# A change to a kernel

A Trainium2 kernel in raw Bass. Each change is traced through the code before it is run; then its result is given, and at the end why.

## The inputs

The reference program's inputs, by name, type and shape:

~~~text
x: float32 [3125, 128]
src: int32 [53125]
dst: int32 [53125]
edge_weight: float32 [53125]
L0_gnn_Wl: float32 [4, 128, 128]
L0_gnn_bl: float32 [4, 128]
L0_gnn_Wr: float32 [4, 128, 128]
L0_gnn_ln_w: float32 [4, 128]
L0_gnn_ln_b: float32 [4, 128]
L1_gnn_W: float32 [128, 128]
L1_gnn_b: float32 [128]
L2_gnn_Wq: float32 [128, 128]
L2_gnn_Wk: float32 [128, 128]
L2_gnn_Wv: float32 [128, 128]
L2_gnn_Wo: float32 [128, 128]
L2_gnn_bo: float32 [128]
L2_gnn_bn1_g: float32 [128]
L2_gnn_bn1_b: float32 [128]
L2_gnn_bn2_g: float32 [128]
L2_gnn_bn2_b: float32 [128]
L2_gnn_W1: float32 [128, 256]
L2_gnn_b1: float32 [256]
L2_gnn_W2: float32 [256, 128]
L2_gnn_b2: float32 [128]
L3_gnn_W: float32 [128, 128]
L3_gnn_b: float32 [128]
~~~

## The kernel

This version passes the check below. Parts that the changes do not touch are left out, as marked.

~~~python
import numpy as np
import concourse.bass as bass
from concourse import mybir
from contextlib import ExitStack, contextmanager
fp32, fp16, bf16, i32 = mybir.dt.float32, mybir.dt.float16, mybir.dt.bfloat16, mybir.dt.int32
ALU = mybir.AluOpType
ACT = mybir.ActivationFunctionType
AX = mybir.AxisListType
N, E, C = 3125, 53125, 128
HEADS, HD = 8, 16
TILE = 125
NT = N // TILE
LANES = 128
CH = -(-E // LANES)
# ... lines 15 to 37 left out
GRP = 4
NG = CH // GRP
VW = C + HEADS
# ... lines 41 to 43 left out
def group_tiles(g):
    first, last = g * GRP * LANES, (g + 1) * GRP * LANES
# ... lines 46 to 48 left out
GTILES = [group_tiles(g) for g in range(NG)]
assert max(len(ts) for ts in GTILES) <= 2
FIRST_OF = [min(g for g in range(NG) if t in GTILES[g]) for t in range(NT)]
LAST_OF = [max(g for g in range(NG) if t in GTILES[g]) for t in range(NT)]
# ... lines 53 to 79 left out
def load_registers(nc, engine, row, hi, in_range=None):
    _, vals = nc.values_load_multi_w_load_instructions(row, engines=[engine], min_val=0, max_val=hi,
                                                       skip_runtime_bounds_check_because=in_range)
    return vals
def build(nc, x, src, dst, Wl, bl, Wr, ln_w, ln_b, W1g, b1g, Wq, Wk, Wv, Wo, bo, bn1_g, bn1_b,
          bn2_g, bn2_b, W1, b1, W2, b2, W3g, b3g, out):
    ET = mybir.EngineType
    V, S, G, T = nc.vector, nc.scalar, nc.gpsimd, nc.tensor
# ... lines 88 to 95 left out
    q_d = dram("q_d", (N, 2 * C), fp16)
    counts_d = dram("counts_d", (TILE, (NT - SPILL) * N), fp16)
    ctx = ExitStack()
    with ctx:
# ... lines 100 to 103 left out
        ps = [ctx.enter_context(nc.psum_tensor(f"bank{i}", [128, 512], fp32)) for i in range(8)]
# ... lines 105 to 112 left out
        parts_all = [sb(f"parts{i}", [128, NT, 2, C], fp16) for i in range(2)]
# ... lines 114 to 129 left out
        kcol = carve_early([LANES, NW], fp16)
        slcol = carve_early([LANES, NW], fp16)
        oh_key = [carve_early([LANES, WKEYS, BATCH], fp16) for _ in range(OHR)]
        oh_sl = [carve_early([LANES, TILE, BATCH], fp16) for _ in range(OHR)]
        iota_kp = carve_early([LANES, WKEYS, BATCH], fp16)
        iota_tp = carve_early([LANES, TILE, BATCH], fp16)
        early_general = early_at[0]
        iota_t = carve_early([LANES, TILE], fp16)
        s1 = ExitStack()
        with s1:
# ... lines 140 to 146 left out
            ended = t("ended", [ROWS, ROWG, NW], fp16)
            iota_w = t("iota_w", [128, NW], fp16)
# ... lines 149 to 152 left out
            ones_h = t("ones_h0", [128, 8], fp16)
            zeros_h = t("zeros_h0", [1, 128], fp16)
# ... lines 155 to 160 left out
            glim = t("glim", [LANES, 2, NG], fp32)
# ... lines 162 to 219 left out
            with nc.Block() as block:
                @block.sync
                def _(sp):
# ... lines 223 to 238 left out
                def _(act):
                    load_rows(act, src_rows, src, src_in)
                    act.wait_ge(warm_ready, 1)
                    S.copy(warm[:, 0:1], warm[:, 1:2])
# ... lines 243 to 250 left out
                    act.dma_start(lnw_all[:, :, :].rearrange("p l c -> p (l c)"),
                                  ln_w.rearrange("l c -> (l c)").unsqueeze(0).to_broadcast([128, 4 * C])).then_inc(w_in, 16)
                    act.dma_start(lnb_all[:, :, :].rearrange("p l c -> p (l c)"),
                                  ln_b.rearrange("l c -> (l c)").unsqueeze(0).to_broadcast([128, 4 * C])).then_inc(w_in, 16)
                    act.wait_ge(edges_t, 1)
                    S.copy(dstN[:, 0:CH], ps[4][:, 0:CH]).then_inc(dstN_ready, 1)
                    for j in range(3):
                        k = min(4, 10 - 4 * j)
                        act.wait_ge(wt_done, j + 1)
                        S.copy(WT[:, 4 * j:4 * j + k, :].rearrange("p w c -> p (w c)"), ps[j][:, 0:k * C]).then_inc(wt_copied, 1)
                    act.wait_ge(alpha_ready, 1)
                    act.wait_ge(x_in, 32)
                    S.activation(parts[0][:, :, 0, :], xf[:, :, :], ACT.Identity, scale=alpha[0:TILE, 0:1])
                @block.gpsimd
                def _(pool):
# ... lines 266 to 273 left out
                    for t_ in range(NT):
                        for side, of in ((0, [g for g in range(NG) if GTILES[g][0] == t_]),
                                         (1, [g for g in range(NG) if GTILES[g][-1] == t_])):
# ... lines 277 to 291 left out
                def _(dve):
# ... lines 293 to 323 left out
                    by_group = lambda tile: tile.rearrange("p (g k) -> p g k", k=GRP)
                    lim = lambda side: glim[:, side, :].unsqueeze(2).to_broadcast([LANES, NG, GRP])
# ... lines 326 to 390 left out
                def _(pe):
                    pe.wait_ge(setup_step, SETUP_CONSTS)
                    T.matmul(ps[3][0:TILE, 0:8], zeros_h[0:1, 0:TILE], zeros_h[0:1, 0:8], start=True, stop=False, skip_group_check=True)
                    for g in range(ROWG):
                        pe.wait_ge(ended_ready, g + 1)
                        for j in range(WBLK):
                            last = T.matmul(ps[3][0:TILE, j:j + 1], ended[:, g, j * TILE:(j + 1) * TILE], ones_h[0:ROWS, 0:1],
# ... lines 398 to 400 left out
                    for p, rows in ((4, dst_rf), (5, src_rf)):
                        for g in range(ROWG):
                            last = T.transpose(ps[p][:, g * ROWS:(g + 1) * ROWS], rows[:, g, :], ident[0:ROWS, 0:ROWS])
                        last.then_inc(edges_t, 1)
                    pe.wait_ge(w_in, 16 * 6)
                    for j in range(3):
                        for k in range(min(4, 10 - 4 * j)):
                            last = T.transpose(ps[j][:, k * C:(k + 1) * C], w_raw[:, 4 * j + k, :], ident[:, :])
                        last.then_inc(wt_done, 1)
                    for j in range(WBLK):
                        pe.wait_ge(sel_ready, j + 1)
                        bank = ps[6][:, j * TILE:(j + 1) * TILE] if j < WBLK - 1 else ps[7][:, 0:TILE]
                        T.transpose(bank, sel[:, j, :], ident[0:TILE, 0:TILE]).then_inc(sel_turned, 1)
                    pe.wait_ge(edge_ok_ready, 1)
                    T.matmul(ps[3][:, 8:10], ones[:, :], edge_ok[:, 4:6], start=True, stop=True, skip_group_check=True
                             ).then_inc(edge_ok_summed, 1)
        counts_all = sb("counts_all", [128, NT * N + 3], fp16)
        counts = counts_all[0:TILE, 0:NT * N].rearrange("p (s d) -> p s d", s=NT)
        s2 = ExitStack()
        with s2:
            t = lambda name, shape, dt: sb(name, shape, dt, s2)
            ones_h = t("ones_h", [LANES, 128], fp16)
            minus_h = t("minus_h", [LANES, 128], fp16)
            past = t("past", [LANES, WN + 1, NW], fp16)
            keyN = t("keyN", [LANES, CHP], fp32)
            slN = t("slN", [LANES, CHP], fp32)
            iota_k = t("iota_k", [LANES, GKEYS], fp16)
# ... lines 428 to 430 left out
            zeros = t("zeros", [LANES, TILE], fp16)
            gen_sl = t("gen_sl", [LANES, BK, TILE + 1], fp16)
# ... lines 433 to 465 left out
            with nc.Block() as block:
                @block.sync
                def _(sp):
# ... lines 469 to 472 left out
                def _(pool):
# ... lines 474 to 478 left out
                def _(dve):
# ... lines 480 to 487 left out
                    with dve.If(general <= 0):
                        for n in range(NBATCH):
# ... lines 490 to 492 left out
                            V.tensor_tensor(oh_key[slot][:, :, 0:k], iota_kp[:, :, 0:k],
                                            kcol[:, cols].unsqueeze(1).to_broadcast([LANES, WKEYS, k]), ALU.is_equal)
                            V.tensor_tensor(oh_sl[slot][:, :, 0:k], iota_tp[:, :, 0:k],
                                            slcol[:, cols].unsqueeze(1).to_broadcast([LANES, TILE, k]), ALU.is_equal).then_inc(oh_ready, 1)
# ... lines 497 to 526 left out
                def _(pe):
                    pe.wait_ge(ones_ready, 2)
                    def degree_piece(j):
# ... lines 530 to 534 left out
                        T.matmul(o, ones_h[:, :], past[:, d, cols], start=True, stop=False)
                        T.matmul(o, minus_h[:, :], past[:, d + 1, cols], start=False, stop=True).then_inc(deg_done, 1)
                    def degrees(b):
# ... lines 538 to 540 left out
                        for s in range(NT):
                            last = T.matmul(ps[4 + b % 2][:, 0:w], ones_h[0:TILE, :], counts[:, s, b * BLK:b * BLK + w],
                                            start=(s == 0), stop=(s == NT - 1))
                        last.then_inc(deg_done, 1)
                    def window(w, slot):
                        a, b = banks(slot)
                        pe.wait_ge(window_free, w + 1)
                        for o in (a, b):
                            T.matmul(o, zeros[:, :], iota_k[:, 0:o.shape[1]], start=True, stop=False, skip_group_check=True)
                        with pe.Fori(0, GSTEPS) as i:
                            n = w * GSTEPS + i
                            for k in range(BK):
                                pe.wait_ge(pair_ready, n * BK + k + 2)
                                T.matmul(a, gen_sl[:, k, 0:TILE], gen_key[:, k, 0:GHALF], start=False, stop=False,
                                         skip_group_check=True)
                                T.matmul(b, gen_sl[:, k, 0:TILE], gen_key[:, k, GHALF:GKEYS], start=False,
                                         stop=False, skip_group_check=True).then_inc(pair_free, 1)
                        for o in (a, b):
                            last = T.matmul(o[:, 0:2], zeros[:, :], iota_k[:, 0:2], start=False, stop=True, skip_group_check=True)
                        last.then_inc(window_done, 1)
                    general = not_all_hit(ET.PE)
                    with pe.If(general <= 0):
                        for n in range(NBATCH):
# ... lines 564 to 566 left out
                            for i in range(in_batch(n)):
                                last = T.matmul(ps[n % 4][0:TILE, i * WKEYS:(i + 1) * WKEYS], oh_sl[n % OHR][:, :, i],
# ... lines 569 to 583 left out
                def _(act):
                    act.sem_inc(window_free, 2)
                    def take_degrees(b):
# ... lines 587 to 589 left out
                        S.copy(inv_deg[:, b * BLK:b * BLK + w], ps[4 + b % 2][:, 0:w]).then_inc(deg_copied, 1)
                    def take_piece(j):
# ... lines 592 to 594 left out
                        S.copy(inv_deg[:, 0:N].rearrange("p (w d) -> p d w", d=WN)[:, d, cols],
                               ps[4 + j % 2][:, 0:cols.stop - cols.start]).then_inc(deg_copied, 1)
                    def evacuate(w, slot):
# ... lines 598 to 600 left out
                        S.copy(counts[:, 0:SA, cols], a.rearrange("p (s d) -> p s d", d=GWN))
                        S.copy(counts[:, SA:NT, cols], b.rearrange("p (s d) -> p s d", d=GWN)).then_inc(window_free, 1)
                    general = not_all_hit(ET.Activation)
                    with act.If(general <= 0):
                        for n in range(NBATCH):
                            act.wait_ge(batch_done, n + 1)
                            k, at0 = in_batch(n), n * BATCH * WN
                            S.copy(counts[:, :, at0:at0 + k * WN].rearrange("p s (w d) -> p s w d", d=WN),
# ... lines 609 to 691 left out
        def layers(ls):
            sl = ExitStack()
            with sl:
                t = lambda name, shape, dt: sb(name, shape, dt, sl)
                tag = f"_{ls[0]}"
# ... lines 697 to 727 left out
                with nc.Block() as block:
                    @block.tensor
                    def _(pe):
                        def sums(l, b, nt, p, sources=range(NT)):
# ... lines 732 to 734 left out
                            for s in sources:
# ... lines 736 to 739 left out
                                for part in range(2):
                                    last = T.matmul(agg_ps[p][:, 0:w], pin[:, s, part, :], counts[:, s, bass.ds(b * BLK, w)],
# ... lines 742 to 745 left out
                            if W_SELF[l] is not None:
                                wait_before_last(pe, "xt_copied", l, b)
                                for j in range(nt):
                                    for part in range(2):
                                        last = T.matmul(xt_ps[p][:, j * TILE:(j + 1) * TILE], pin[:, b * q + j, part, :],
                                                        ident_a[0:TILE, min(l, 4), :], start=(part == 0), stop=(part == 1))
                                last.then_inc(w_S("xt_done"), 1)
                        def project(l, b, nt, p):
# ... lines 754 to 756 left out
                            if own:
                                pe.wait_ge(bias_step, BIAS_STEPS * (ls.index(l) + 1))
                                T.matmul(y_ps[p][0:TILE, 0:nt * C], ones3[:, :],
# ... lines 760 to 762 left out
                            for j in range(nt):
                                y = y_ps[p][0:TILE, j * C:(j + 1) * C]
                                cols = slice(j * TILE, (j + 1) * TILE)
                                if own:
                                    T.matmul(y, xt_sb[:, cols], wt[:, 1, :], start=False, stop=False, skip_group_check=True)
                                last = T.matmul(y, agg_sb[:, cols], wt[:, 0, :], start=not own, stop=True, skip_group_check=own)
                            last.then_inc(w_S("y_done"), 1)
                        def turn_out(b, nt):
# ... lines 771 to 774 left out
                            for j in range(nt):
                                for part in range(2):
                                    last = T.matmul(xt_ps[b % 2][:, j * TILE:(j + 1) * TILE], parts[1][:, b * q + j, part, :],
                                                    ident_a[0:TILE, 4, :], start=(part == 0), stop=(part == 1))
                            last.then_inc(x2_turned, 1)
                        def project_and_turn(l, b, nt, p):
                            project(l, b, nt, p)
                            if KINDS[l] == "message":
                                if b == 1:
                                    pe.wait_ge(ones_b_ready, 1)
                                    pe.wait_ge(reach_ready, 1)
                                    T.matmul(ps[6][:, 0:2 * C], ones_b, reach_w.rearrange("p w c -> p (w c)"),
# ... lines 787 to 799 left out
                    def _(act):
                        def take_own(l, b, nt, p):
                            if W_SELF[l] is not None:
# ... lines 803 to 805 left out
                                S.copy(xt_sb[:, 0:w], xt_ps[p][:, 0:w]).then_inc(w_S("xt_copied"), 1)
                        def finish(l, b, nt, p):
# ... lines 808 to 810 left out
                            def std_of(k):
                                act.wait_ge(w_S("stats_ready"), at("stats_ready", l, b, k))
                                S.activation(std[:, 0:nt], mv[:, 0:nt, 1], ACT.Sqrt, bias=eps_t[0:TILE, 0:1]).then_inc(w_S("std_ready"), 1)
                            if kind == "sage":
                                std_of(1)
                                act.wait_ge(w_S("z_ready"), at("z_ready", l, b, 1))
                                S.activation(pout[:, tiles, 0, :], z_, ACT.Relu, scale=alpha[0:TILE, l + 1:l + 2])
                                S.activation(u_, z_, ACT.Relu).then_inc(w_S("relu_ready"), 1)
# ... lines 819 to 821 left out
                            if kind == "final":
                                act.wait_ge(w_S("y_done"), at("y_done", l, b, 1))
                                act.wait_ge(w_S("z_ready"), at("z_ready", l, b))
                                S.activation(u_, y_ps[p][0:TILE, 0:nt * C].rearrange("p (j c) -> p j c", c=C),
                                             ACT.Relu).then_inc(w_S("relu_ready"), 1)
                            else:
                                act.wait_ge(w_S("z_ready"), at("z_ready", l, b, 1))
                                S.activation(u_, z_, ACT.Relu).then_inc(w_S("relu_ready"), 1)
                            std_of(PER[kind]["stats_ready"])
                            if kind != "final":
                                act.wait_ge(w_S("z_ready"), at("z_ready", l, b, 2))
                                S.activation(pout[:, tiles, 0, :], z_, ACT.Copy, scale=ALPHA_LN).then_inc(w_S("relu_ready"), 1)
# ... lines 834 to 838 left out
                    def _(dve):
# ... lines 840 to 854 left out
                        def finish(l, b, nt, p):
# ... lines 856 to 876 left out
                            if kind in ("sage", "sage_res"):
# ... lines 878 to 880 left out
                                st.run(V.tensor_tensor(z_, z_, lnw[:, :].unsqueeze(1).to_broadcast([TILE, nt, C]), ALU.mult))
                                V.tensor_tensor(z_, z_, lnb[:, :].unsqueeze(1).to_broadcast([TILE, nt, C]), ALU.add).then_inc(w_S("z_ready"), 1)
# ... lines 883 to 950 left out
                        for n, l in enumerate(ls):
# ... lines 952 to 958 left out
                            if W_SELF[l] is not None:
# ... lines 960 to 971 left out
                                bias_st.run(V.tensor_copy(bias_rows[:, :, :], bias_row[:, :].unsqueeze(1).to_broadcast([3, q, C])))
# ... lines 973 to 975 left out
                    def _(sp):
# ... lines 977 to 983 left out
                        for l in ls:
# ... lines 985 to 987 left out
                            if W_SELF[l] is None:
                                sp.dma_start(lnw[:, :], b1g.unsqueeze(0).to_broadcast([TILE, C])).then_inc(layer_in, 16)
                            else:
                                sp.dma_start(wt[:, 1, :], wt_d[:, W_SELF[l], :]).then_inc(layer_in, 16)
                                sp.dma_start(bias[:, :], (bl[l, :] if l < 4 else b3g).unsqueeze(0).to_broadcast([3, C])).then_inc(layer_in, 16)
                            if l < 4:
                                sp.dma_start(lnw[:, :], ln_w[l, :].unsqueeze(0).to_broadcast([TILE, C])).then_inc(layer_in, 16)
                                sp.dma_start(lnb[:, :], ln_b[l, :].unsqueeze(0).to_broadcast([TILE, C])).then_inc(layer_in, 16)
# ... lines 996 to 1021 left out
        def carve(shape, dt=fp32):
            lanes, dims = shape[0], shape[1:]
            n = int(np.prod(dims)) * (1 if dt == fp16 else 2)
            view = counts_all[0:lanes, arena_at[0]:arena_at[0] + n]
            view = view if dt == fp16 else view.bitcast(dt)
            arena_at[0] += n + (-n) % 16
            assert arena_at[0] <= NT * N + 3
            names = "abcde"[:len(dims)]
            if len(dims) == 1:
                return view
            return view.rearrange(f"p ({' '.join(names)}) -> p {' '.join(names)}", **{k: d for k, d in zip(names, dims)})
        Q = carve([TILE, NT, 2, C], fp16)
        acc = carve([TILE, NT, VW])
        arena_mid = arena_at[0]
        x2 = parts[1]
        def transposed(pe, out_ps, tiles, nt):
            for j in range(nt):
                for part in range(2):
                    last = T.matmul(out_ps[:, j * TILE:(j + 1) * TILE], x2[:, tiles + j, part, :], ident_a[0:TILE, 4, :],
                                    start=(part == 0), stop=(part == 1))
            return last
        def blocks():
            for b in range(NBLK + 1):
                yield b, b * BLK, min(BLK, N - b * BLK), b * (BLK // TILE), min(BLK, N - b * BLK) // TILE
        def column(ap):
            return ap.unsqueeze(1)
        wo = sb("wo", [C, C], fp32)
        bcol6 = sb("bcol6", [C, 11], fp32)
        cols_in = sem("cols_in")
        s5 = ExitStack()
# ... lines 1052 to 1065 stand in the diff
            rel_rows = spare[0:NG, 2 * GRP * LANES:3 * GRP * LANES]
            oh16 = parts_all[0][:, :, :, :].rearrange("p t h c -> p (t h c)")[:, 0:OHS * GRP * OHW].rearrange(
                "p (r k n) -> p r k n", r=OHS, k=GRP)
            oh32 = shared[:, 0:TILE]
            iota_n = t("iota_n", [LANES, OHW], fp16)
            ident_h = t("ident_h", [LANES, LANES], fp16)
            idx = [t("idx0", [LANES, 2], i32)]
            score = [t(f"score{i}", [LANES, GRP * HEADS], fp32) for i in range(2)]
            srcidx = carve([LANES, CHP], i32)
            reldst = carve([LANES, CHP])
            dst_l = t("dst_l", [LANES, CH], fp32)
            qidx = t("qidx", [LANES, CH], i32)
            qidx_f = t("qidx_f", [LANES, CH], fp32)
            win_start = t("win_start", [LANES, NT], fp32)
            lane_bias = t("lane_bias", [LANES, 3], fp32)
            rel_all = t("rel_all", [LANES, NT], fp32)
            att_in = sem("att_in")
            acc_step = sem("acc_step")
            q_out_done = sem("q_out_done")
            att_consts = sem("att_consts")
            kv_in = [sem(f"kv_in{i}") for i in range(RING)]
            pool_waits = sem("pool_waits")
            prod_ready = sem("prod_ready")
            score_sum = sem("score_sum")
            score_ready = sem("score_ready")
            a_ready = sem("a_ready")
            va_ready = sem("va_ready")
            hi_part = sem("hi_part")
            lo_part = sem("lo_part")
            oh_ready = sem("oh_ready")
            rel_step = sem("rel_step")
            spread_done = sem("spread_done")
            away_ready = sem("away_ready")
            ohT_ready = sem("ohT_ready")
            qe_done = sem("qe_done")
            seg_done = sem("seg_done")
# ... lines 1102 to 1112 left out
            with s4:
                hn_T = [carve([C, BLK]) for _ in range(2)]
                kv_out = [carve([TILE, 4, 2 * C]) for _ in range(2)]
# ... lines 1116 to 1129 left out
                with nc.Block() as block:
                    @block.sync
                    def _(sp):
# ... lines 1133 to 1143 left out
                    def _(pool):
# ... lines 1145 to 1154 left out
                    def _(pe):
                        pe.wait_ge(w_scaled, 3)
                        for i, (b, d0, w, t0, nt) in enumerate(order):
# ... lines 1158 to 1160 left out
                            for j in range(nt):
# ... lines 1162 to 1166 left out
                                T.matmul(kv_ps[n % 3][0:TILE, 0:2 * C], hn, wkvq[:, 0:2, :].rearrange("p w c -> p (w c)"),
                                         start=True, stop=True)
                                T.matmul(ps[5 + n % 3][0:TILE, 0:C], hn, wkvq[:, 2, :], start=True, stop=True).then_inc(qkv_done, 1)
                    @block.vector
                    def _(dve):
# ... lines 1172 to 1181 left out
                        V.tensor_copy(ident_h[:, :], ident[:, :])
# ... lines 1183 to 1191 left out
                            for j in range(nt):
                                n = first_tile[i] + j
                                dve.wait_ge(qkv_done, n + 1)
                                V.tensor_copy(Q[:, t0 + j, 0, :], ps[5 + n % 3][0:TILE, 0:C]).then_inc(q_high, 1)
                                if n:
                                    q_low(n - 1, done)
                                done = t0 + j
                        q_low(NT - 1, done)
                    @block.scalar
                    def _(act):
                        act.wait_ge(bn_var, 1)
                        S.activation(bcol[:, 2:3], bmv[:, 1:2], ACT.Sqrt, bias=eps_t[:, 0:1]).then_inc(bn_std, 1)
                        act.wait_ge(bn_ready, 1)
                        def norm(i):
                            act.wait_ge(x2_turned, min(i, NBLK) + NBLK if i >= 2 else NBLK + 1)
                            if i >= 2:
                                act.wait_ge(qkv_done, first_tile[i - 1])
                            w = order[i][2]
                            S.activation(hn_T[i % 2][:, 0:w], ps[2 + i % 2][:, 0:w], ACT.Identity,
                                         scale=bcol[:, 4:5], bias=bcol[:, 5:6]).then_inc(hn_ready, 1)
                        norm(0)
                        for i, (b, d0, w, t0, nt) in enumerate(order):
                            if i < NBLK:
                                norm(i + 1)
                            if i >= 2:
                                act.wait_ge(kv_out_done[i % 2], 32 * (i // 2))
                            for j in range(nt):
                                n = first_tile[i] + j
# ... lines 1220 to 1227 stand in the diff
                @block.sync
                def _(sp):
                    sp.dma_start(q_d.rearrange("(t p) c -> p t c", p=TILE), Q[:, :, :, :].rearrange("p t h c -> p t (h c)")
                                 ).then_inc(q_out_done, 16)
                    sp.dma_start(wo[:, :], Wo).then_inc(cols_in, 16)
                    for i, col in ((0, bn2_g), (1, bn2_b), (7, bo), (8, b1[0:C]), (9, b1[C:2 * C]), (10, b2)):
                        sp.dma_start(bcol6[:, i:i + 1], column(col)).then_inc(cols_in, 16)
                    sp.wait_ge(cols_in, 16 * 7)
                    sp.wait_ge(q_out_done, 16)
                @block.gpsimd
                def _(pool):
                    wide = windows_spanned(ET.Pool)
                    def gather(out_rows, table_d, index, signal):
                        G.indirect_dma_start(out=out_rows, out_offset=None, in_=table_d,
                                             in_offset=bass.IndirectOffsetOnAxis(ap=index, axis=0)).then_inc(signal, 16)
                    with pool.If(wide <= 1):
                        for g in range(NG):
                            if g >= RING:
                                pool.wait_ge(va_ready, g - RING + 1)
                            for k in range(GRP):
                                c = g * GRP + k
                                gather(kv[:, g % RING, k, :], kv_d, srcidx[:, c:c + 1], kv_in[g % RING])
                    with pool.Else():
                        pool.wait_ge(oh_ready, 1)
                        pool.sem_inc(pool_waits, 1)
                        pool.wait_ge(q_out_done, 16)
                        pool.sem_inc(pool_waits, 1)
                        with pool.Fori(0, CH) as c:
                            pool.wait_ge(gen_added, c * NT + 1)
                            pool.sem_inc(pool_waits, 1)
                            G.tensor_copy(idx[0][:, 0:1], srcidx[:, bass.ds(c, 1)]).then_inc(gen_idx, 1)
                            G.tensor_copy(idx[0][:, 1:2], qidx[:, bass.ds(c, 1)]).then_inc(gen_idx, 1)
                            pool.wait_ge(gen_idx, c * 2 + 2)
                            pool.sem_inc(pool_waits, 1)
                            gather(kv[:, 0, 0, :], kv_d, idx[0][:, 0:1], gen_in)
                            gather(kv[:, 0, 1, 0:C].bitcast(fp16), q_d, idx[0][:, 1:2], gen_in)
                @block.vector
                def _(dve):
                    wide = windows_spanned(ET.DVE)
                    iota_ps = ps[6][:, 0:OHW]
                    sums_ps = [ps[6][:, 256 + 32 * i:288 + 32 * i] for i in range(2)]
                    V.tensor_copy(iota_ps, iota_n[:, :])
                    V.memset(ps[4][:, :], 0.0).then_inc(att_consts, 1)
                    dve.sem_inc(gen_added, 1)
                    dve.wait_ge(att_consts, 1)
                    def one_hots(n):
                        shape = [LANES, GRP, len(GTILES[n]) * TILE + LANES - TILE]
                        V.tensor_tensor(oh16[:, n % OHS, :, 0:shape[2]], iota_ps[:, 0:shape[2]].unsqueeze(1).to_broadcast(shape),
                                        reldst[:, n * GRP:(n + 1) * GRP].unsqueeze(2).to_broadcast(shape),
# ... lines 1277 to 1285 stand in the diff
                            if LAST_OF[tile] == n:
                                dve.wait_ge(seg_done, n + 1)
                                high, low = (tile_ps[tile % 2][0:TILE, part, :] for part in range(2))
                                V.tensor_copy(acc[:, tile, :], high).then_inc(tile_taken, 1)
                                dve.wait_ge(tile_taken, 2 * tile + 1)
                                V.tensor_tensor(acc[:, tile, :], acc[:, tile, :], low, ALU.add).then_inc(tile_taken, 1)
                    with dve.If(wide <= 1):
                        V.tensor_copy(rel16, reldst[:, 0:CH]).then_inc(rel_step, 1)
                        for n in range(AHEAD):
                            one_hots(n)
                        for g in range(NG):
                            r = g % RING
                            dve.wait_ge(kv_in[r], (g // RING + 1) * 16 * GRP)
                            dve.wait_ge(qe_done, g + 1)
# ... lines 1300 to 1306 stand in the diff
                                            axis=AX.X, op=ALU.add).then_inc(score_sum, 1)
                            dve.wait_ge(score_sum, g + 1)
                            V.tensor_scalar(score[g % 2][:, :], sums_ps[g % 2], 5.0, -5.0, ALU.min, ALU.max).then_inc(score_ready, 1)
                            if g:
                                low_part(g - 1)
                            if g + AHEAD < NG:
                                if g + AHEAD >= OHS:
                                    dve.wait_ge(seg_done, g + AHEAD - OHS + 1)
                                one_hots(g + AHEAD)
                            dve.wait_ge(a_ready, g + 1)
                            V.tensor_tensor(VA[g % 2][:, :, 0:C].rearrange("p k (h c) -> p k h c", h=HEADS),
                                            kv[:, r, :, C:2 * C].rearrange("p k (h c) -> p k h c", h=HEADS),
                                            a_ps[g % 2].unsqueeze(3).to_broadcast([LANES, GRP, HEADS, HD]),
                                            ALU.mult).then_inc(va_ready, 1)
                            if g >= 3:
                                take_tiles(g - 3)
                        low_part(NG - 1)
                        for n in range(NG - 3, NG):
                            take_tiles(n)
                    with dve.Else():
                        dve.sem_inc(oh_ready, 1)
                        with dve.Fori(0, CH) as c:
                            dve.wait_ge(gen_in, (c + 1) * 32)
                            q_parts = kv[:, 0, 1, 0:C].bitcast(fp16)
                            V.tensor_tensor(prod[:, 1, :], q_parts[:, 0:C], q_parts[:, C:2 * C], ALU.add).then_inc(gen_q, 1)
                            dve.wait_ge(gen_q, c + 1)
                            V.tensor_tensor(prod[:, 0, :], kv[:, 0, 0, 0:C], prod[:, 1, :], ALU.mult).then_inc(prod_ready, 1)
                            V.tensor_scalar(rel_all[:, :], win_start[:, :], dst_l[:, bass.ds(c, 1)], None, ALU.add)
                            dve.wait_ge(prod_ready, c + 1)
                            V.tensor_reduce(out=score[0][:, 0:HEADS], in_=prod[:, 0, :].rearrange("p (h c) -> p h c", h=HEADS),
                                            axis=AX.X, op=ALU.add).then_inc(score_sum, 1)
                            dve.wait_ge(score_sum, c + 1)
                            V.tensor_scalar(score[0][:, 0:HEADS], score[0][:, 0:HEADS], 5.0, -5.0, ALU.min, ALU.max).then_inc(gen_score, 1)
                            dve.wait_ge(gen_a, c + 1)
                            V.tensor_tensor(VA[0][:, 0, 0:C].rearrange("p (h c) -> p h c", h=HEADS),
                                            kv[:, 0, 0, C:2 * C].rearrange("p (h c) -> p h c", h=HEADS),
                                            VA[0][:, 0, C:VW].unsqueeze(2).to_broadcast([LANES, HEADS, HD]), ALU.mult)
                            with dve.Fori(0, NT) as w:
                                dve.wait_ge(gen_added, c * NT + w + 1)
                                V.tensor_scalar(oh32, iota_n[:, 0:TILE], rel_all[:, bass.ds(w, 1)], None,
                                                ALU.is_equal).then_inc(gen_oh, 1)
                                dve.wait_ge(gen_seg, c * NT + w + 1)
                                V.tensor_tensor(acc[:, bass.ds(w, 1), :], acc[:, bass.ds(w, 1), :],
                                                ps[4][0:TILE, 0:VW].unsqueeze(1), ALU.add).then_inc(gen_added, 1)
                @block.tensor
                def _(pe):
                    pe.wait_ge(att_consts, 1)
                    wide = windows_spanned(ET.PE)
                    def spread(n):
                        if n >= 2:
                            pe.wait_ge(ohT_ready, n - 1)
                        T.matmul(ps[n % 2][:, :], ident_h[0:NG, n:n + 1].to_broadcast([NG, LANES]), rel_rows[:, :],
# ... lines 1359 to 1371 stand in the diff
                        pe.wait_ge(oh_ready, n + 1)
                        pe.wait_ge(hi_part, n + 1)
                        pe.wait_ge(lo_part, n + 1)
                        for w, tile in enumerate(GTILES[n]):
                            if tile >= 2 and n == FIRST_OF[tile]:
# ... lines 1377 to 1383 stand in the diff
                        pe.wait_ge(rel_step, REL_CAST)
                        for k in range(GRP):
                            last = T.transpose(ps[1][:, :].bitcast(fp16)[0:NG, k * LANES:(k + 1) * LANES],
                                               rel16.rearrange("p (g k) -> p g k", k=GRP)[:, :, k], ident_h[:, :])
# ... lines 1388 to 1404 stand in the diff
                        with pe.Fori(0, CH) as c:
                            with pe.Fori(0, NT) as w:
                                pe.wait_ge(gen_oh, c * NT + w + 1)
                                T.matmul(ps[4][0:TILE, 0:VW], oh32, VA[0][:, 0, :], start=True,
                                         stop=True).then_inc(gen_seg, 1)
                @block.scalar
                def _(act):
                    wide = windows_spanned(ET.Activation)
                    def distances(n):
                        act.wait_ge(spread_done, n + 1)
                        if n:
                            act.wait_ge(ohT_ready, n)
                        nw = len(GTILES[n])
                        for w in range(nw):
                            last = S.activation(away[0:TILE, w, :, :].rearrange("p k n -> p (k n)"), ps[n % 2][0:TILE, :], ACT.Abs,
                                                bias=lane_bias[0:TILE, w:w + 1])
# ... lines 1421 to 1456 stand in the diff
                            act.wait_ge(gen_score, c + 1)
                            S.activation(VA[0][:, 0, C:VW], score[0][:, 0:HEADS], ACT.Exp).then_inc(gen_a, 1)
        arena_at[0] = arena_mid
        s6 = ExitStack()
        with s6:
            t = lambda name, shape, dt: sb(name, shape, dt, s6)
            wvT = [carve([C, BLK]) for _ in range(2)]
            h2T = parts_all[0][:, :, :, :].rearrange("p t h c -> p (t h c)").bitcast(fp32)
            rden = carve([TILE, NT, HEADS])
            w1 = t("w1", [C, 2 * C], fp32)
            w2 = t("w2", [C, 2, C], fp32)
            hn = shared[:, 0:BLK]
            hid = [t(f"hid{i}", [C, 2, BLK], fp32) for i in range(2)]
            arena_at[0] = (NT - 1) * N + 16 - (NT - 1) * N % 16
            u = [carve([TILE, BLK // TILE, C]) for _ in range(2)]
            bst = t("bst6", [C, NBLK + 1, 6], fp32)
            bmv = t("bmv6", [C, 2], fp32)
            bcol = bcol6
            b2_added = sem("b2_added")
            stats = t("stats6", [TILE, 4, 6], fp32)
            mv = t("mv6", [TILE, 4, 2], fp32)
            std = t("std6", [TILE, 4], fp32)
            rstd = t("rstd6", [TILE, 4], fp32)
            ff_in = sem("ff_in")
            rden_step = sem("rden_step")
            wv_ready = sem("wv_ready")
            wvt_done = sem("wvt_done")
            wvt_copied = sem("wvt_copied")
# ... lines 1485 to 1501 left out
            with nc.Block() as block:
                @block.sync
                def _(sp):
# ... lines 1505 to 1511 left out
                def _(pe):
                    def turn(b, nt, t0):
# ... lines 1514 to 1516 left out
                        for j in range(nt):
                            last = T.transpose(ps[b % 2][:, j * TILE:(j + 1) * TILE], acc[:, t0 + j, 0:C], ident[0:TILE, 0:TILE])
                        last.then_inc(wvt_done, 1)
                    def hidden(b, w):
# ... lines 1521 to 1523 left out
                        for j in range(2):
                            last = T.matmul(ps[4 + j][:, 0:w], w1[:, j * C:(j + 1) * C], hn[:, 0:w], start=True, stop=True)
# ... lines 1526 to 1528 left out
                    for b, d0, w, t0, nt in every:
# ... lines 1530 to 1534 left out
                        for j in range(nt):
                            o = ps[2 + b % 2][:, j * TILE:(j + 1) * TILE]
                            T.matmul(o, wo[:, :], wvT[b % 2][:, j * TILE:(j + 1) * TILE], start=True, stop=False)
                            for part in range(2):
                                last = T.matmul(o, x2[:, t0 + j, part, :], ident_a[0:TILE, 4, :], start=False, stop=(part == 1))
# ... lines 1540 to 1542 left out
                    for b, d0, w, t0, nt in every:
# ... lines 1544 to 1548 left out
                        for j in range(nt):
                            y = ps[6 + b % 2][0:TILE, j * C:(j + 1) * C]
                            cols = slice(j * TILE, (j + 1) * TILE)
                            T.matmul(y, hid[b % 2][:, 0, cols], w2[:, 0, :], start=True, stop=False)
                            T.matmul(y, hid[b % 2][:, 1, cols], w2[:, 1, :], start=False, stop=False)
                            last = T.matmul(y, h2T[:, d0 + j * TILE:d0 + (j + 1) * TILE], ident[:, :], start=False, stop=True)
                        last.then_inc(ff_done, 1)
                @block.scalar
                def _(act):
                    act.wait_ge(b2_added, 1)
                    every = list(blocks())
                    def copy_turned(b, w):
# ... lines 1561 to 1563 left out
                        S.copy(wvT[b % 2][:, 0:w], ps[b % 2][:, 0:w]).then_inc(wvt_copied, 1)
                    copy_turned(0, BLK)
                    for b, d0, w, t0, nt in every:
# ... lines 1567 to 1569 left out
                        S.activation(h2T[:, d0:d0 + w], ps[2 + b % 2][:, 0:w], ACT.Identity, bias=bcol[:, 7:8]).then_inc(h2_copied, 1)
                    act.wait_ge(bn2_var, 1)
                    S.activation(bcol[:, 2:3], bmv[:, 1:2], ACT.Sqrt, bias=eps_t[:, 0:1]).then_inc(bn2_std, 1)
                    act.wait_ge(bn2_ready, 1)
                    act.wait_ge(h2_copied, NBLK + 1)
                    def norm(b, d0, w):
                        if b:
                            act.wait_ge(hid_done, b)
                        S.activation(hn[:, 0:w], h2T[:, d0:d0 + w], ACT.Identity, scale=bcol[:, 4:5],
                                     bias=bcol[:, 5:6]).then_inc(hn2_ready, 1)
                    def relu(b, w):
# ... lines 1581 to 1583 left out
                        for j in range(2):
                            last = S.activation(hid[b % 2][:, j, 0:w], ps[4 + j][:, 0:w], ACT.Relu, bias=bcol[:, 8 + j:9 + j])
# ... lines 1586 to 1589 left out
                    def high_part(b, t0, nt):
                        act.wait_ge(u_normed, b + 1)
                        S.activation(x2[:, t0:t0 + nt, 0, :], u[b % 2][:, 0:nt, :], ACT.Copy, scale=ALPHA_LN).then_inc(hi_ready, 1)
                    for b, d0, w, t0, nt in every:
# ... lines 1594 to 1600 left out
                        S.activation(std[:, 0:nt], mv[:, 0:nt, 1], ACT.Sqrt, bias=eps_t[0:TILE, 0:1]).then_inc(u_std, 1)
                    high_part(NBLK, NBLK * BLK // TILE, NT - NBLK * BLK // TILE)
                @block.vector
                def _(dve):
                    V.tensor_tensor(bcol[:, 7:8], bcol[:, 7:8], bcol[:, 10:11], ALU.add).then_inc(b2_added, 1)
                    st = Steps(dve, rden_step)
                    st.run(V.tensor_scalar(rden[:, :, :], acc[:, 0:NT, C:VW], 1e-20, att_scale[0:TILE, V_SCALE:V_SCALE + 1],
                                           ALU.max, ALU.mult))
                    st.run(V.reciprocal(rden[:, :, :], rden[:, :, :]))
                    for b, d0, w, t0, nt in blocks():
                        wv = acc[:, t0:t0 + nt, 0:C].rearrange("p t (h c) -> p t h c", h=HEADS)
                        V.tensor_tensor(wv, wv, rden[:, t0:t0 + nt, :].unsqueeze(3).to_broadcast([TILE, nt, HEADS, HD]),
# ... lines 1613 to 1669 left out
~~~

## The check

Each version is built for the chip and then run in the instruction-level simulator with its race detector on. The run must end, and the outputs must be finite and agree with the reference within bounds. A version can fail by a data race, a semaphore race, a deadlock, NaN or inf, wrong values, a read of memory that it has not written, or a refusal by the build. The simulator fills memory that was never written with NaN and refuses most reads of bytes that still belong to an earlier tile.

## Change 1, to the kernel above

~~~diff
--- before.py
+++ after.py
@@ -1052,14 +1052,15 @@
         with s5:
             t = lambda name, shape, dt: sb(name, shape, dt, s5)
             RING = 3
+            DEEP = 3
             AHEAD = 1
             OHS = 4
             OHW = 2 * LANES
             kv = carve([LANES, RING, GRP, 2 * C])
             prod = carve([LANES, GRP, C])
             VA = [carve([LANES, GRP, VW]) for _ in range(2)]
-            VAp = [t(f"VAp{i}", [LANES, 2, GRP, VW], fp16) for i in range(2)]
-            ohT = [carve([TILE, 2, GRP, LANES], fp16) for _ in range(2)]
+            VAp = [carve([LANES, 2, GRP, VW], fp16) for _ in range(DEEP)]
+            ohT = [carve([TILE, 2, GRP, LANES], fp16) for _ in range(DEEP)]
             spare = parts_all[0][:, :, :, :].rearrange("p t h c -> p (t h c)")[:, OHS * GRP * OHW:]
             REL_CAST, REL_TURNED, REL_COPIED = 1, 2, 3
             away = spare[:, 0:2 * GRP * LANES].rearrange("p (w k n) -> p w k n", w=2, k=GRP)
@@ -1220,8 +1221,9 @@
                                 act.wait_ge(qkv_done, n + 1)
                                 S.copy(kv_out[i % 2][:, j, :], kv_ps[n % 3][0:TILE, 0:2 * C]).then_inc(kv_copied, 1)
             tile_ps = [ps[4 + i][:, 0:2 * VW].rearrange("p (h c) -> p h c", h=2) for i in range(2)]
+            pick_ps = [ps[2], ps[3], ps[7]]
             rel16 = away[:, :, :, :].rearrange("p w k n -> p (w k n)")[:, 0:CH]
-            a_ps = [ps[7][:, 32 * i:32 * i + 32].rearrange("p (k h) -> p k h", h=HEADS) for i in range(2)]
+            a_ps = [ps[6][:, 320 + 32 * i:352 + 32 * i].rearrange("p (k h) -> p k h", h=HEADS) for i in range(2)]
             def windows_spanned(engine):
                 return load_registers(nc, engine, flags[0:1, 0:4], NT)[1]
             with nc.Block() as block:
@@ -1277,9 +1279,9 @@
                                         ALU.is_equal).then_inc(oh_ready, 1)
                     def low_part(n):
                         dve.wait_ge(hi_part, n + 1)
-                        if n >= 2:
-                            dve.wait_ge(seg_done, n - 1)
-                        V.tensor_tensor(VAp[n % 2][:, 1, :, :], VA[n % 2][:, :, :], VAp[n % 2][:, 0, :, :],
+                        if n >= DEEP:
+                            dve.wait_ge(seg_done, n - DEEP + 1)
+                        V.tensor_tensor(VAp[n % DEEP][:, 1, :, :], VA[n % 2][:, :, :], VAp[n % DEEP][:, 0, :, :],
                                         ALU.subtract).then_inc(lo_part, 1)
                     def take_tiles(n):
                         for tile in range(NT):
@@ -1300,7 +1302,7 @@
                             if g:
                                 dve.wait_ge(score_sum, g)
                             V.tensor_tensor(prod[:, :, :], kv[:, r, :, 0:C],
-                                            ps[2 + g % 2][:, 0:GRP * C].rearrange("p (k c) -> p k c", k=GRP),
+                                            pick_ps[g % DEEP][:, 0:GRP * C].rearrange("p (k c) -> p k c", k=GRP),
                                             ALU.mult).then_inc(prod_ready, 1)
                             dve.wait_ge(prod_ready, g + 1)
                             V.tensor_reduce(out=sums_ps[g % 2], in_=prod[:, :, :].rearrange("p k (h c) -> p (k h) c", h=HEADS),
@@ -1359,13 +1361,13 @@
                                  start=True, stop=True).then_inc(spread_done, 1)
                     def pick(n):
                         pe.wait_ge(ohT_ready, n + 1)
-                        if n >= 2:
-                            pe.wait_ge(prod_ready, n - 1)
+                        if n >= DEEP:
+                            pe.wait_ge(prod_ready, n - DEEP + 1)
                         nw = len(GTILES[n])
                         for k in range(GRP):
                             for w in range(nw):
                                 for part in range(2):
-                                    last = T.matmul(ps[2 + n % 2][:, k * C:(k + 1) * C], ohT[n % 2][:, w, k, :],
+                                    last = T.matmul(pick_ps[n % DEEP][:, k * C:(k + 1) * C], ohT[n % DEEP][:, w, k, :],
                                                     Q[:, GTILES[n][w], part, :], start=(w + part == 0), stop=(w + part == nw))
                         last.then_inc(qe_done, 1)
                     def sums(n):
@@ -1377,7 +1379,7 @@
                                 pe.wait_ge(tile_taken, 2 * (tile - 1))
                             for k in range(GRP):
                                 last = T.matmul(tile_ps[tile % 2], oh16[:, n % OHS, k, w * TILE:w * TILE + LANES],
-                                                VAp[n % 2][:, :, k, :], start=(n == FIRST_OF[tile] and k == 0),
+                                                VAp[n % DEEP][:, :, k, :], start=(n == FIRST_OF[tile] and k == 0),
                                                 stop=(n == LAST_OF[tile] and k == GRP - 1))
                         last.then_inc(seg_done, 1)
                     with pe.If(wide <= 1):
@@ -1388,17 +1390,16 @@
                         last.then_inc(rel_step, 1)
                         pe.wait_ge(rel_step, REL_COPIED)
                         spread(0)
-                        spread(1)
-                        pick(0)
-                        spread(2)
-                        pick(1)
+                        for n in range(DEEP):
+                            spread(n + 1)
+                            pick(n)
                         for g in range(NG):
-                            if g + 3 < NG:
-                                spread(g + 3)
+                            if g + DEEP + 1 < NG:
+                                spread(g + DEEP + 1)
                             if g >= 2:
                                 sums(g - 2)
-                            if g + 2 < NG:
-                                pick(g + 2)
+                            if g + DEEP < NG:
+                                pick(g + DEEP)
                         sums(NG - 2)
                         sums(NG - 1)
                     with pe.Else():
@@ -1421,36 +1422,36 @@
                         last.then_inc(away_ready, 1)
                     def turned_one_hots(n):
                         act.wait_ge(away_ready, n + 1)
-                        if n >= 2:
-                            act.wait_ge(qe_done, n - 1)
+                        if n >= DEEP:
+                            act.wait_ge(qe_done, n - DEEP + 1)
                         nw = len(GTILES[n])
                         flat = lambda tile: tile.rearrange("p w k n -> p (w k n)")
-                        S.activation(flat(ohT[n % 2][:, 0:nw, :, :]), flat(away[0:TILE, 0:nw, :, :]), ACT.Relu,
+                        S.activation(flat(ohT[n % DEEP][:, 0:nw, :, :]), flat(away[0:TILE, 0:nw, :, :]), ACT.Relu,
                                      bias=lane_bias[0:TILE, 2:3], scale=-1.0).then_inc(ohT_ready, 1)
                     def high_part(n):
                         act.wait_ge(va_ready, n + 1)
-                        if n >= 2:
-                            act.wait_ge(seg_done, n - 1)
-                        S.copy(VAp[n % 2][:, 0, :, :], VA[n % 2][:, :, :]).then_inc(hi_part, 1)
+                        if n >= DEEP:
+                            act.wait_ge(seg_done, n - DEEP + 1)
+                        S.copy(VAp[n % DEEP][:, 0, :, :], VA[n % 2][:, :, :]).then_inc(hi_part, 1)
                     with act.If(wide <= 1):
                         act.wait_ge(rel_step, REL_TURNED)
                         S.copy(rel_rows[:, :], ps[1][:, :].bitcast(fp16)[0:NG, 0:GRP * LANES]).then_inc(rel_step, 1)
-                        for n in range(2):
+                        for n in range(DEEP):
                             distances(n)
                             turned_one_hots(n)
                         for g in range(NG):
                             if g:
                                 high_part(g - 1)
-                            if g + 2 < NG:
-                                distances(g + 2)
+                            if g + DEEP < NG:
+                                distances(g + DEEP)
                             act.wait_ge(score_ready, g + 1)
                             if g >= 2:
                                 act.wait_ge(lo_part, g - 1)
                             by_head = score[g % 2][:, :].rearrange("p (k h) -> p k h", h=HEADS)
                             S.activation(a_ps[g % 2], by_head, ACT.Exp)
                             S.activation(VA[g % 2][:, :, C:VW], by_head, ACT.Exp).then_inc(a_ready, 1)
-                            if g + 2 < NG:
-                                turned_one_hots(g + 2)
+                            if g + DEEP < NG:
+                                turned_one_hots(g + DEEP)
                         high_part(NG - 1)
                     with act.Else():
                         with act.Fori(0, CH) as c:
~~~

### Trace

1. Hunks in order.
 - Hunk 1: `DEEP = 3` is new. `VAp` goes from two `t(...)` tensors to three carved views, and `ohT` goes from two carved views to three.
 - Hunk 2: `pick_ps = [ps[2], ps[3], ps[7]]` is new. `a_ps` moves from bank 7 to columns 320 to 383 of bank 6.
 - Hunk 3: `low_part` indexes `VAp` by `n % DEEP` and waits `seg_done` for `n - DEEP + 1`.
 - Hunk 4: the product reads `pick_ps[g % DEEP]`.
 - Hunk 5: `pick` writes `pick_ps[n % DEEP]`, reads `ohT[n % DEEP]`, and waits `prod_ready` for `n - DEEP + 1`.
 - Hunk 6: `sums` reads `VAp[n % DEEP]`.
 - Hunk 7: the TensorE prologue and loop run `spread` up to g + 4 and `pick` up to g + 3.
 - Hunk 8: ScalarE's `turned_one_hots`, `high_part`, prologue and loop use depth 3.

2. Space in the arena. `counts_all` has 25 · 3125 + 3 = 78128 fp16 elements. `Q` takes 6400, `acc` 25 · 136 · 2 = 6800, `kv` 3 · 4 · 256 · 2 = 6144, `prod` 1024 and the two `VA` 2176. The three `VAp` take 3264 and the three `ohT` 3072. That makes 28880 before the index tiles and the s4 buffers, which are a few thousand more on the printed shapes. The assert holds with wide room. `VAp` leaves its own SBUF allocation, so the rest of SBUF shrinks. `carve` gives disjoint ranges, and both high and low parts of `VAp` are written before `sums` reads them (`hi_part`, `lo_part`). Closed.

3. `ohT` reuse. With CH = 416 and NG = 104, `turned_one_hots(3)` rewrites slot 0 after `qe_done` ≥ 1, which is `pick(0)` complete. At n = 50 it waits 48, which is `pick(47)`, slot 2, the same as 50 % 3. At n = 103 it waits 101, `pick(100)`, slot 1. `pick(n)` waits `ohT_ready` n + 1. Closed.

4. `VAp` reuse. `high_part(3)` waits `seg_done` ≥ 1, so `sums(0)` has finished with slot 0. `low_part(3)` waits the same value and also `hi_part` ≥ 4. At n = 103 both wait 101, which covers `sums(100)`. `VA` itself is still two deep. Its C:VW columns are rewritten at g only after `lo_part` ≥ g - 1, meaning `low_part(g - 2)`. The DVE write at g comes after `a_ready` g + 1, which follows that same wait. Closed.

5. The picks in banks 2, 3 and 7. `pick(3)` rewrites bank 2 after `prod_ready` ≥ 1, the product of g = 0. `pick(5)` rewrites bank 7 after `prod_ready` ≥ 3, the product of g = 2. The product has one PSUM input and one SBUF input, so the one-PSUM-input limit is kept. Two w windows use `start=(w + part == 0)` with `stop=(w + part == nw)`: nw = 1 stops at part 1, nw = 2 stops at w = 1, part 1. Each k group finishes before the next starts in the bank, so its cleared written-bits hurt no open group. Bank 7 no longer holds `a_ps`, so ScalarE is not in it. Closed.

6. Do the longer prologues lock? TensorE runs spread(0), spread(1), pick(0), spread(2), pick(1), spread(3), pick(2). spread(2) needs `ohT_ready` 1, spread(3) needs 2, pick(2) needs 3. ScalarE gives three `ohT_ready` from distances 0 to 2 with no `qe_done` wait. At g = 0 TensorE's spread(4) needs `ohT_ready` 3, present; pick(3) needs `ohT_ready` 4 and `prod_ready` 1. ScalarE reaches turned_one_hots(3) after `score_ready` 1, which DVE gives after `qe_done` 1 and kv. ScalarE's distances(3) needs `spread_done` 4, already issued. At g = 50 TensorE's spread(54) needs `ohT_ready` 53, turned_one_hots(52) in ScalarE's trip 49, which needs `score_ready` 50 and so `pick(49)`, issued in trip 46. `sums(48)` needs `lo_part` 49, given in DVE trip 49. At the end g = 99 issues spread(103) and g = 100 issues pick(103); ScalarE issues distances(103) at g = 100. Totals are 104 each. No cycle.

7. Spread banks. spread(n) overwrites `ps[n % 2]` after `ohT_ready` n - 1, so turned_one_hots(n - 2), which follows distances(n - 2) through `away_ready`, is complete. distances(n) rewrites `away` after `ohT_ready` n. Still correct at depth 3. Closed.

8. Bank 6 now. Its users are `iota_ps = ps[6][:, 0:OHW]` at columns 0 to 255, `sums_ps` at 256 to 319, and `a_ps` at 320 to 383. Columns are disjoint, so no bytes overlap. Does any access by one engine run beside one by the other? DVE in trip 0 issues the clamp with `.then_inc(score_ready, 1)`, skips `low_part`, and with `g + AHEAD` = 1 < 4 needs no `seg_done` before `one_hots(1)`. That instruction reads `iota_ps` in bank 6 on all 128 partitions, over `[LANES, GRP, nw * TILE + 3]`: at least 4 · 128 = 512 elements per lane. Only afterwards comes `dve.wait_ge(a_ready, g + 1)`.

9. ScalarE in trip 0 does `act.wait_ge(score_ready, g + 1)` and then `S.activation(a_ps[g % 2], by_head, ACT.Exp)`, which writes bank 6 on 128 partitions. The same `score_ready` increment releases it while DVE goes on to `one_hots(1)`. Is there another edge? ScalarE's wait is on `score_ready`, and for g ≥ 2 on `lo_part` g - 1, which comes from the preceding DVE trip. Neither follows `one_hots(g + 1)`. `oh_ready` is waited for by TensorE only, in `sums`. Nothing orders the Exp against the iota read, in any trip up to g = 102.

10. The Trainium skill's page on PSUM (PSUM — Partial Sum Buffer) says that two different engines in one bank and 32-partition quadrant at once raise a collision even on disjoint columns, with a ScalarE write against a VectorE read included, and that the hardware does not arbitrate. Before the change `a_ps` had bank 7 apart, and DVE read it only after `a_ready`, so this exposure is new.

11. Other accesses to bank 6. DVE's reduce into `sums_ps` at g + 1 follows `a_ready` g + 1, which is signalled by the second Exp on ScalarE's FIFO queue. The `a_ps` read in the `VA` product follows `a_ready` too. Rewriting `a_ps[g % 2]` at g + 2 comes after `high_part(g + 1)`, waiting `va_ready` g + 2. These are ordered; only `one_hots` is not.

12. Weighing. Depth-3 slot counts, waits and space close. The one fault is the unordered pair in bank 6: ScalarE's Exp into `a_ps` against DVE's read of `iota_ps` in `one_hots(g + 1)`, released by one `score_ready` increment already in trip 0 and repeated in the trips up to 102. The bytes differ, so values would stay right if only bytes were compared; the check counts a bank conflict as a race. The forecast is a data race by PSUM bank conflict.

Verdict before the run: it fails with a data race (chance of passing: 10 in 100).

### Result

The version failed with a data race.

~~~text
PsumBankConflict: PSUM bank conflict (core 0): Activation WRITE(bank6) and the earlier DVE READ(bank6) both use PSUM bank 6, partitions 0-31, and nothing orders them: the earlier instruction is DVE instruction #1225 and engine Activation is only synchronized with DVE instructions through #1224.
Prior Instruction I-10265 : DVE TensorTensor out=[dt.float16@parts0_set+1024:[[6400, 128], [256, 4], [1, 128]]] in=[dt.float32@bank6_set:[[512, 128], [0, 4], [1, 128]], dt.float32@counts_all_set+38324:[[39064, 128], [1, 4], [0, 128]]] op=AluOpType.is_equal  update:S[oh_ready]++1
Current Instruction I-14923 : ACT Activation wait:S[score_ready]>=1 out=[dt.float32@bank6_set+320:[[512, 128], [1, 32]]] in=[dt.float32@score0_set:[[32, 128], [1, 32]], 0, 1, 0] func=ActivationFunctionType.Exp 
~~~

## Trying a fix

Steps 8 and 9 found it: Activation instruction I-14923 is the Exp into `a_ps[0]`, column 320; DVE instruction #1225 is the `iota_ps` read of `one_hots(1)`, after the clamp #1224. Moving `a_ps` set it off. Reading `iota_n` from SBUF removes the pair without a new wait.

~~~diff
--- before.py
+++ after.py
@@ -1267,7 +1267,5 @@
                 def _(dve):
                     wide = windows_spanned(ET.DVE)
-                    iota_ps = ps[6][:, 0:OHW]
                     sums_ps = [ps[6][:, 256 + 32 * i:288 + 32 * i] for i in range(2)]
-                    V.tensor_copy(iota_ps, iota_n[:, :])
                     V.memset(ps[4][:, :], 0.0).then_inc(att_consts, 1)
                     dve.sem_inc(gen_added, 1)
@@ -1275,5 +1273,5 @@
                     def one_hots(n):
                         shape = [LANES, GRP, len(GTILES[n]) * TILE + LANES - TILE]
-                        V.tensor_tensor(oh16[:, n % OHS, :, 0:shape[2]], iota_ps[:, 0:shape[2]].unsqueeze(1).to_broadcast(shape),
+                        V.tensor_tensor(oh16[:, n % OHS, :, 0:shape[2]], iota_n[:, 0:shape[2]].unsqueeze(1).to_broadcast(shape),
                                         reldst[:, n * GRP:(n + 1) * GRP].unsqueeze(2).to_broadcast(shape),
                                         ALU.is_equal).then_inc(oh_ready, 1)
~~~

Bank 6 then holds only `sums_ps` and `a_ps`. DVE's accesses there end with the clamp before `score_ready` and resume after `a_ready`, so each Exp is ordered on both sides. `iota_n` holds the same 256 columns that were copied, exactly, and it is already read in the general branch. The comparison now takes fp16 and fp32 inputs from SBUF, as `low_part` does. No count or space changes; a fault hidden later in the depth-3 ring is the main risk. Chance of passing: 88 in 100.

The patched version passed the check.

The run confirms that this conflict is gone and that none hides behind it; the patched version was not run on a chip. It cures the fault: `one_hots` leaves bank 6, and its overlap with the Exp stays, without a new wait. It gives up the PSUM copy of `iota_n`, so the comparison takes both tensors from SBUF. Another place is ScalarE, in each trip up to g = 102, with a wait for `oh_ready` ≥ g + 2 before the Exp into `a_ps`; that was not run. That #1224 is the clamp is inferred from program order.

## Why change 1 failed

The rule, in the message and in the Trainium skill's PSUM page, is per bank and 32-partition quadrant, so disjoint columns do not help. Before the change, bank 7 kept the Exp apart from `iota_ps`. The page says the chip raises PSUM_COLLISION (status 1004), colliding reads mostly get wrong data, and a write that collides only with a read landed intact. A chip is therefore harmed when the two overlap; not run.

The trace in hindsight. The forecast was right, for the real cause. Steps 8 and 9 decided it, with the exact pair and trip; step 10 supplied the rule.

Step 2 is false in "The assert holds with wide room". The message puts `reldst` for n = 1 at fp32 element 38324, fp16 76648 of 78128. `reldst` thus starts at 76640, with 1488 left from there. The sum 28880 is right, but the arena's starting point was left out and taken as low. The build did accept the sizes. `kv_out` alone takes 4096 fp16 elements, so the s4 buffers cannot follow `reldst` as that step's sum has them; where the arena is set for them is in left-out lines.

Step 9 is false in "`oh_ready` is waited for by TensorE only": the `pool.Else()` branch has `pool.wait_ge(oh_ready, 1)`. ScalarE still never waits for it, so the finding stands.

The patched version keeps depth 3, the pick banks 2, 3 and 7, both `spread` banks and `a_ps` in bank 6. Its pass supports steps 3 to 7 in the simulator, and step 11 in that the other bank 6 accesses are ordered.

To carry over. When a PSUM tile is moved into a bank that already holds others, list every access of another engine to that bank in the same 32-partition quadrants, reads of long-lived constants such as `iota_ps` included, and find what orders each pair, whatever the columns.
